# A change to a kernel

A Trainium2 kernel in raw Bass. Each change is traced through the code before it is run; then its result is given, and at the end why.

## The inputs

From the reference program:

~~~python
kernel_name = 'mk_hybrid_d1_jaxref_r8_4b864a'
~~~

The reference program's inputs, by name, type and shape:

~~~text
L0_attn_a_hidden_states: float32 [32, 256, 128]
L0_attn_a_Wq: float32 [128, 128]
L0_attn_a_bq: float32 [128]
L0_attn_a_Wk: float32 [128, 128]
L0_attn_a_bk: float32 [128]
L0_attn_a_Wv: float32 [128, 128]
L0_attn_a_bv: float32 [128]
L0_attn_a_rel_bias: float32 [32, 16]
L0_attn_b_qkv_proj: float32 [384, 128]
L0_attn_b_qkv_bias: float32 [384]
L0_attn_b_out_proj: float32 [128, 128]
L0_attn_b_out_bias: float32 [128]
L0_ffn_sg: float32 [352, 128]
L0_ffn_su: float32 [352, 128]
L0_ffn_sd: float32 [128, 352]
L0_ffn_rg: float32 [7, 352, 128]
L0_ffn_ru: float32 [7, 352, 128]
L0_ffn_rd: float32 [7, 128, 352]
L0_ffn_wr: float32 [7, 128]
L0_ffn_rb: float32 [7]
~~~

## The kernel

This version passes the check below. Parts that the changes do not touch are left out, as marked.

~~~python
import numpy as np
import concourse.bass as bass
from concourse import mybir
F32 = mybir.dt.float32
F32R = mybir.dt.float32r
I32 = mybir.dt.int32
U32 = mybir.dt.uint32
ALU = mybir.AluOpType
ACT = mybir.ActivationFunctionType
AX = mybir.AxisListType
P = 128
BATCH, SEQ, D = 32, 256, 128
HEADS, DH = 16, 8
BUCKETS = 32
EXPERTS, INNER = 8, 352
CHUNK = 512
TOK = CHUNK // P
PASSES = BATCH * SEQ // CHUNK
GROUPS = HEADS // 4
UNITS = 2 * HEADS
TILES = ((0, P), (P, 2 * P), (2 * P, INNER))
FT = len(TILES)
ROUTED = EXPERTS - 1
# ... lines 24 to 28 left out
Z_RING = 4
# ... lines 30 to 38 stand in the diff
SPARE = ROUTED * REGION
ROWS = SPARE + BLOCK
NB = 2 * MOST // BLOCK + ROUTED - 1
LOOPED = 4
X_RING = 4
OUT_ROWS = MOST + BLOCK
# ... lines 45 to 51 stand in the diff
USES = {"A": {"S0": HEADS, "S1": HEADS, "T": UNITS, "O": 2 * 2 * GROUPS, **CHAIN},
        "B": {"S0": 2, "S1": 1, "T": 2, "O": 1 + TOK, **CHAIN}}
# ... lines 54 to 56 left out
C_EOFF = C_TRI + P
# ... lines 58 to 64 stand in the diff
C_ALL = C_SELECT + len(COPIES) * P
def constants():
# ... lines 67 to 76 left out
    for t in range(TOK):
        c[:, C_IDS + t] = t * P + p
# ... lines 79 to 84 stand in the diff
        n = max(SEQ - 1 - x, 0)
# ... lines 86 to 94 left out
    def __init__(self, kind, j, off=0, step=1):
        self.kind, self.j, self.off, self.step = kind, j, off, step
# ... lines 97 to 99 left out
        self.two = (self.number if self.fixed else off) % 2
# ... lines 101 to 104 left out
    def by(self, per, add=0):
# ... lines 106 to 108 left out
    def count(self, per, n):
        before = 0 if self.kind == "A" else PASSES * per["A"]
        return self.by(per[self.kind], CREDIT + before + n)
def same(n):
    return {"A": n, "B": n}
NORM_PARTS, ROUTE_PARTS = 4 + NEWTON, 5
WORK = {
# ... lines 116 to 121 left out
    "turn2": {"pe": 0.5, "act": 0.5}, "begin": {"dve": 1.0, "pe": 0.1, "pool": 0.7},
# ... lines 123 to 130 stand in the diff
    "A": {"first": "longest chain", "experts": 1.0, "hand over": 0.3, "work": {}},
# ... lines 132 to 136 left out
def needs_attention(kind, eng, step, n):
# ... lines 138 to 184 left out
    if step == "norm2":
# ... lines 186 to 192 stand in the diff
        return [("act", "turn2", 0)] if eng == "pe" else [("pe", "logits", 0)]
    if step == "route":
        if eng == "act":
            return [("dve", "route", 1)]
        return [("dve", "route", n - 1) if n else ("dve", "logits", 0)] + ([("act", "route", 1)] if n == 3 else [])
    if step == "twin":
        return []
    if step == "tally":
        return [("dve", "route", ROUTE_PARTS - 1)]
    if step == "rank":
        return [("pool", "tally", 0)] if eng == "pe" else [("pe", "rank", 0)]
    if step == "place":
        return [("dve", "rank", 0), ("pool", "twin", 0)]
    if step == "begin":
        return {"pe": [("dve", "begin", 0)], "dve": [("act", "turn2", 0)], "pool": []}[eng]
    if step == "gate":
        if eng == "pe":
            return [("dve", "gate", n - 1)] if n else [("pe", "begin", 0)]
        if eng == "act":
            return [("pe", "gate", n)] + ([("dve", "up", n - 2)] if n > 1 else [])
        return [("act", "gate", n)]
# ... lines 214 to 226 stand in the diff
        if eng == "pe":
            return [("act", "sum", 0)]
        return [("pe", "end", 0)] if eng == "dve" else [("dve", "end", 0)]
def needs_before(kind, eng, step, n):
    last = NORM_PARTS - 1
    if step in ("turn2", "twin", "keep") and eng in ("pe", "pool"):
# ... lines 233 to 274 left out
def steps_experts():
# ... lines 276 to 288 stand in the diff
        return n == 1
    if eng != "pe" and step in ("bscores", "bmix"):
# ... lines 291 to 305 stand in the diff
    total = {e: [len(l) or 1 for l in left[e]] for e in FLOW}
# ... lines 307 to 318 left out
    before = {t: needs_before(kind, *t) for t in needs}
# ... lines 320 to 322 left out
        earlier = {t: end - shift for t, end in done.items()}
# ... lines 324 to 359 left out
def run_passes(engine, name, attention, experts, blocks, before=lambda: None, after=lambda: None):
    def run(steps, this, following, ahead):
        before()
        for is_expert, step, n in steps[name]:
# ... lines 364 to 370 left out
    for kind in "AB":
# ... lines 372 to 381 left out
class Blk:
    def __init__(self, kind, i, k):
        self.kind, self.i, self.k = kind, i, k
        self.b = i * LOOPED + k
        self.half = "AB".index(kind)
        self.two, self.four = k % 2, k % X_RING
    def step(self, by):
        return Blk(self.kind, self.i, self.k + by)
    def count(self, per, n):
        return self.i * (LOOPED * per) + (CREDIT + (self.half * NB + self.k) * per + n)
# ... lines 392 to 405 stand in the diff
    body(Blk(kind, 0, NB - 1), "last")
# ... lines 407 to 411 left out
def program(nc, x, w_qk, b_qk, w_vvo, b_rows, rel, w_raw, wr, const, out):
    def sb(name, shape, dt=F32):
        return nc.alloc_sbuf_tensor(name, shape, dt)
    cst = sb("cst", [P, C_KEPT])
# ... lines 416 to 419 left out
    bcol = sb("bcol", [P, 2, 2])
# ... lines 421 to 431 stand in the diff
    xn = sb("xn", [P, TOK, D])
    xnT = sb("xnT", [P, CHUNK])
# ... lines 434 to 455 left out
    xf = sb("xf", [P, CHUNK])
# ... lines 457 to 468 left out
    where = sb("where", [P, TOK * 2])
    slots = sb("slots", [P, TOK * 2], I32)
    tot = sb("tot", [1, 8])
    over = sb("over", [1, 8, 16])
# ... lines 473 to 477 left out
    reached = sb("reached", [1, NB, 8])
# ... lines 479 to 493 stand in the diff
    total = sb("total", [P, CHUNK])
# ... lines 495 to 498 left out
    xbh = sb("xbh", [P, 2, CHUNK], F32R)
    xbl = sb("xbl", [P, 2, CHUNK], F32R)
    yo = sb("yo", [P, 2, TOK, D])
    trev = z[0:HEADS, 2, :]
    relb = z[0:BUCKETS, 3, 0:HEADS]
    early = xs[:, :, :, :].rearrange("p r t c -> p (r t c)")
# ... lines 505 to 508 left out
    bank = {n: nc.alloc_psum_tensor(f"bank_{n}", [P, 512], F32) for n in BANKS}
    bank.update(Q0=bank["E0"], Q1=bank["E1"], PY=bank["Y"])
    trev_dram = nc.dram_tensor("trev_dram", [HEADS, 512], F32).ap()
    x2 = nc.dram_tensor("x2", [OUT_ROWS, D], F32).ap()
    w_split = nc.dram_tensor("w_split", [ROUTED, P, WROW], F32).ap()
    sent = nc.dram_tensor("sent", [ROWS, RW], F32).ap()
    summed_in = {"A": x2, "B": out}
    sem = nc.alloc_semaphore
    setup_landed, weights_landed = sem("setup_landed"), sem("weights_landed")
    trev_stored, bias_landed = sem("trev_stored"), sem("bias_landed")
    flipped, bias_ready = sem("flipped"), sem("bias_ready")
    raw_landed, split_stored = [sem(f"raw_landed_{k}") for k in range(2)], sem("split_stored")
# ... lines 521 to 527 stand in the diff
    normed1, kept, qk_cut, exp_done = sem("normed1"), sem("kept"), sem("qk_cut"), sem("exp_done")
    turned, h1_part, normed2 = sem("turned"), sem("h1_part"), sem("normed2")
    gap_ready, e2_ready, routed, vstep = sem("gap_ready"), sem("e2_ready"), sem("routed"), sem("vstep")
    h_routed, stepped = sem("h_routed"), sem("stepped")
    twinned, tallied, slots_ready, scattered = (sem(n) for n in ("twinned", "tallied", "slots_ready", "scattered"))
# ... lines 533 to 547 stand in the diff
        return p.count({k: USES[k][name] for k in "AB"}, n + 1)
# ... lines 549 to 551 left out
    def alone(eng):
        if eng not in passed:
            passed[eng] = sem(f"passed_{len(passed)}")
        eng.sem_inc(passed[eng], 1)
# ... lines 556 to 559 left out
    def high(n):
        return TILES[n][1] - TILES[n][0]
# ... lines 562 to 569 stand in the diff
        return bank[("Y", "S0")[blk.two]]
# ... lines 571 to 575 left out
    def turn_bank(n):
        return bank[("T", "E2")[n % 2]]
    def turned_out(eng, copy, p, n):
# ... lines 579 to 596 stand in the diff
            sp.sem_inc(stored, 16)
            sp.dma_start(relb, rel).then_inc(setup_landed, 16)
            sp.dma_start(hot, const[0:BUCKETS, C_HOT:C_HOT + 512]).then_inc(setup_landed, 16)
            sp.dma_start(cst[:, :], const[:, 0:C_KEPT]).then_inc(setup_landed, 16)
# ... lines 601 to 603 left out
            def load(p):
                sp.wait_ge(normed1, p.count(same(1), 0))
                sp.wait_ge(kept, p.count(same(1), 0))
                if p.kind == "A":
                    src = x[bass.ds(p.by(CHUNK), CHUNK), :].rearrange("(t p) d -> p t d", p=P)
                    sp.dma_start(xin[:, :, :], src).then_inc(x_landed, 16)
# ... lines 610 to 616 stand in the diff
            sp.dma_start(proj[:, :, :, :], w_qk).then_inc(weights_landed, 16)
# ... lines 618 to 626 left out
# ... lines 627 to 641 stand in the diff
            def blocks(kind):
# ... lines 643 to 649 stand in the diff
                    sp.dma_start(sent[bass.ds(at, BLOCK), :].rearrange("(p t) c -> p t c", t=TOK), void[:, :, :]
                                 ).then_inc(tails_stored, 16)
                sp.wait_ge(tails_stored, 16 * ROUTED * (k + 1))
                def body(blk, where):
                    at = sp.value_load(table[0:1, 0, bass.ds(blk.b, 1)], min_val=0, max_val=SPARE)
                    e = sp.value_load(table[0:1, 1, bass.ds(blk.b, 1)], min_val=0, max_val=ROUTED - 1)
                    sp.wait_ge(bx_turned, blk.count(1, 1 - X_RING))
                    alone(sp)
# ... lines 658 to 664 stand in the diff
                    w = w_split[bass.ds(e, 1), :, :].rearrange("a p c -> (a p) c")
                    sp.wait_ge(bup_done, blk.count(FT, -FT))
                    alone(sp)
# ... lines 668 to 674 stand in the diff
                    load(Pass("B", 0))
                    load(Pass("B", 1))
                with sp.Fori(0, PASSES - 2) as i:
# ... lines 678 to 687 stand in the diff
                pool.wait_ge(normed2, p.count(same(1), 0))
                pool.wait_ge(h1F_ready, p.count(same(1), 0))
                alone(pool)
                if p.kind == "A":
                    pool.tensor_copy(h1[:, :, :], xin[:, :, :]).then_inc(kept, 1)
                else:
                    pool.tensor_tensor(h1[:, :, :], xin[:, :, :], spread(bc[:, 2 * P:3 * P], 1, TOK),
                                       ALU.add).then_inc(kept, 1)
            def attention(p, step, n):
                if step == "keep":
                    keep(p)
            def experts(p, step, n):
# ... lines 700 to 707 left out
                elif step == "twin":
# ... lines 709 to 712 left out
                    half = "AB".index(p.kind)
# ... lines 714 to 728 left out
                elif step == "place":
                    pool.wait_ge(routed, p.count(same(1), 1))
                    pool.wait_ge(slots_ready, p.count(same(1), 1))
                    pool.wait_ge(twinned, p.count(same(2), 2))
                    alone(pool)
                    for t in range(TOK):
                        for k in range(2):
                            n = 2 * t + k
# ... lines 737 to 744 stand in the diff
# ... lines 745 to 749 left out
# ... lines 750 to 770 stand in the diff
            pool.tensor_copy(ids[:, :, :], cst[:, C_IDS:C_IDS + 2 * TOK].rearrange("p (k t) -> p k t", k=2)
                             ).then_inc(stepped, 1)
            def attention_but_first(p, step, n):
                if p.kind == "B" or not p.first:
                    attention(p, step, n)
# ... lines 776 to 804 stand in the diff
# ... lines 805 to 808 left out
                if step == "turn1":
                    act.wait_ge(filled["PY"], use(p, "PY", 0))
                    act.activation(xnT[:, :], bank["PY"][:, :], ACT.Copy).then_inc(emptied["PY"], 1)
                elif step == "qk":
                    s, half = f"Q{n}", "AB".index(p.kind)
# ... lines 814 to 836 left out
            def experts(p, step, n):
# ... lines 838 to 844 left out
                elif step == "end":
                    act.wait_ge(emptied["Y"], use(p, "Y", 3))
                    if p.kind == "A":
                        dst = x2[bass.ds(p.by(CHUNK), CHUNK), :].rearrange("(t p) d -> p t d", p=P)
                        act.dma_start(dst, xo[:, :, :]).then_inc(stored, 16)
# ... lines 850 to 852 left out
                elif step == "gate":
                    m = high(n)
                    act.wait_ge(gate_done, p.count(same(FT), n + 1))
# ... lines 856 to 866 stand in the diff
                    act.activation(total[:, :], bank["Y"][:, :], ACT.Copy).then_inc(summed, 1)
# ... lines 868 to 886 stand in the diff
                    act.activation(total[:, :], down_bank(blk)[:, :], ACT.Copy).then_inc(bsummed, 1)
# ... lines 888 to 894 stand in the diff
                    last.then_inc(by_ready, 1)
                def body(blk, where):
                    if where == "first":
                        block_x(blk)
                    tanh(blk, 0)
# ... lines 900 to 913 stand in the diff
                run_blocks(act, kind, body)
            act.wait_ge(setup_dve, 8)
            run_passes(act, "act", attention, experts, blocks)
        @block.vector
# ... lines 918 to 924 stand in the diff
# ... lines 925 to 935 left out
            steps = [0]
            def then(instruction):
                mark(instruction)
                settle()
# ... lines 940 to 1077 left out
            def experts(p, step, n):
                if step == "logits":
                    dve.wait_ge(filled["Y"], use(p, "Y", 1))
                    dve.tensor_tensor(lg[:, :, :], bank["Y"][:, 0:8 * TOK].rearrange("p (t e) -> p t e", t=TOK),
                                      spread(bc[:, 3 * P:3 * P + 8], 1, TOK), ALU.add).then_inc(emptied["Y"], 1)
# ... lines 1083 to 1088 left out
                    dve.tensor_tensor(place[:, :, :], bank["Y"][:, 0:8 * TOK].rearrange("p (t e) -> p t e", t=TOK),
                                      spread(cst[:, C_EOFF:C_EOFF + 8], 1, TOK), ALU.add).then_inc(emptied["Y"], 1)
# ... lines 1091 to 1095 left out
                elif step == "begin":
# ... lines 1097 to 1100 left out
                    dve.tensor_tensor(xl[:, :], xf[:, :], xh[:, :].bitcast(F32), ALU.subtract).then_inc(xl_ready, 1)
                elif step == "gate":
                    m = high(n)
                    dve.wait_ge(th_ready, p.count(same(FT), n + 1))
                    a = th[0:m, n, :]
                    dve.scalar_tensor_tensor(out=a, in0=a, scalar=1.0, in1=product_bank(2 * n)[0:m, :], op0=ALU.add,
                                             op1=ALU.mult).then_inc(a_ready, 1)
                elif step == "up":
# ... lines 1109 to 1119 stand in the diff
                    dve.wait_ge(stored, p.by(16, 16) if p.kind == "A" else p.by(64, 16 * (PASSES + 1)))
                    dve.tensor_tensor(xo[:, :, :], bank["Y"][:, :].rearrange("p (t d) -> p t d", t=TOK), h1F[:, :, :], ALU.add
                                      ).then_inc(emptied["Y"], 1)
            def make_table(kind):
                k = "AB".index(kind)
                dve.wait_ge(tot_ready, 2 * k + 1)
                then(dve.tensor_copy(tot[:, :], bank["T"][0:1, 0:8]))
# ... lines 1127 to 1137 left out
                then(dve.tensor_tensor(moved[:, :, :], reached[:, :, :], spread(delta[:, :], 1, NB), ALU.mult))
                then(dve.tensor_reduce(offs[:, :], moved[:, :, :], AX.X, ALU.add))
# ... lines 1140 to 1145 stand in the diff
                dve.sem_inc(table_ready, 1)
# ... lines 1147 to 1157 stand in the diff
                    dve.wait_ge(bth_ready, blk.count(FT, n + 1))
                    a = th[0:m, n, :]
                    dve.scalar_tensor_tensor(out=a, in0=a, scalar=1.0, in1=in_blocks(q)[0:m, :], op0=ALU.add, op1=ALU.mult
# ... lines 1161 to 1167 stand in the diff
                        block_x(blk)
                    product_of(blk, 0)
# ... lines 1170 to 1178 stand in the diff
        def _(pe):
# ... lines 1180 to 1200 left out
            def attention(p, step, n):
                half = "AB".index(p.kind)
# ... lines 1203 to 1217 left out
                elif step == "spread":
# ... lines 1219 to 1222 left out
                    hi, lo = 2 * m, 2 * m + 1
# ... lines 1224 to 1271 left out
                elif step == "bscores":
# ... lines 1273 to 1280 left out
                    for g in range(GROUPS):
                        c = (t * GROUPS + g) * 32
                        for j in range(4):
                            lo = t * P + 32 * j
# ... lines 1285 to 1315 left out
            def product(dst, high_w, low_w, high_x, low_x, start=True, stop=True):
                pe.matmul(dst, high_w, high_x, start=start, stop=False)
                pe.matmul(dst, high_w, low_x, start=False, stop=False)
                return pe.matmul(dst, low_w, high_x, start=False, stop=stop)
            def experts(p, step, n):
# ... lines 1321 to 1336 left out
                elif step == "begin":
                    pe.wait_ge(xl_ready, p.count(same(1), 1))
                    if p.kind == "A":
                        pe.wait_ge(weights_cut, EXPERTS)
                        pe.wait_ge(void_ready, 3)
                    alone(pe)
                elif step == "gate":
# ... lines 1344 to 1364 stand in the diff
                        last = pe.transpose(bank["Y"][:, t * P:(t + 1) * P], total[:, t * P:(t + 1) * P], ident)
                    last.then_inc(filled["Y"], 1)
            def blocks(kind):
                end = Pass(kind, PASSES - 1)
                for name in HELD:
                    pe.wait_ge(emptied[name], use(end, name, last_use(end, name)))
                pe.wait_ge(h_ready, end.count(same(FT), FT))
                k = "AB".index(kind)
                pe.matmul(bank["T"][:, 0:8], ones[:, :], seen[:, TOK, :], start=True,
                          stop=True).then_inc(tot_ready, 1)
# ... lines 1375 to 1381 stand in the diff
                def gate(blk, n):
                    m, two = high(n), blk.two
                    if n == 0:
                        pe.wait_ge(bxl_ready, blk.count(1, 1))
                        pe.wait_ge(gu_landed[two], 16 * blk.turn_of(2))
                    pe.wait_ge(ba_ready, blk.count(FT, n - 1))
                    hi, lo = gate_up(w_gu[:, two, :], n, 0)
                    product(in_blocks(2 * (3 * blk.k + n))[0:m, :], hi, lo, xbh[:, two, :], xbl[:, two, :]
                            ).then_inc(bgate_done, 1)
                def up(blk, n):
                    m, two = high(n), blk.two
                    pe.wait_ge(bh_ready, blk.count(FT, n - 1))
                    hi, lo = gate_up(w_gu[:, two, :], n, 1)
                    product(in_blocks(2 * (3 * blk.k + n) + 1)[0:m, :], hi, lo, xbh[:, two, :], xbl[:, two, :]
                            ).then_inc(bup_done, 1)
                def down(blk, n):
                    m = high(n)
# ... lines 1399 to 1409 stand in the diff
                    for t in range(TOK):
                        last = pe.transpose(bank["O"][:, t * P:(t + 1) * P], total[:, t * P:(t + 1) * P], ident)
                    last.then_inc(by_turned, 1)
                def body(blk, where):
                    late = None if where == "first" else blk.step(-1)
                    if where == "first":
                        turn_x(blk)
                    gate(blk, 0)
                    up(blk, 0)
                    if where != "last":
                        turn_x(blk.step(1))
# ... lines 1421 to 1429 stand in the diff
                    up(blk, 2)
                    down(blk, 0)
                    if where == "last":
                        down(blk, 1)
                        down(blk, 2)
                        turn_y(blk)
# ... lines 1436 to 1438 left out
def kernel(**inputs):
# ... lines 1440 to 1445 left out
    def weights(g, u, d):
        down = np.zeros((DN, D), np.float32)
# ... lines 1448 to 1468 left out
~~~

## The check

Each version is built for the chip and then run in the instruction-level simulator with its race detector on. The run must end, and the outputs must be finite and agree with the reference within bounds. A version can fail by a data race, a semaphore race, a deadlock, NaN or inf, wrong values, a read of memory that it has not written, or a refusal by the build. The simulator fills memory that was never written with NaN and refuses most reads of bytes that still belong to an earlier tile. The race detector takes semaphore waits and drains, with what follows from them, as order. Queue order serves between TensorE's matmuls and transposes, except in the row-tile case below; on another engine it does not order a compute instruction's write after an earlier compute instruction's read, whatever the distance. It also counts as data races, when nothing orders them, two engines on one PSUM bank and 32-partition quadrant, reads included; two matmuls from different row tiles of one tiling mode into one bank and quadrant; and two Pool instructions in which different Q7 cores both read or both write the same 16 partitions, the cores being counted from each operand's start partition. A wait on an engine's compute instruction covers its earlier compute instructions. Most reads of SBUF or PSUM bytes last written under another tensor's name are refused, padding included.

## Change 1, to the kernel above

~~~diff
--- before.py
+++ after.py
@@ -30,9 +30,9 @@
 PT_RING = 5
 NM_RING = 8
 H_RING = 3
-CUT_RING = 3
 RW = P + 4
 COL_W, COL_ID = P, P + 1
+ADDS = 16 * TOK
 BLOCK = 512
 MOST = BATCH * SEQ
 REGION = MOST + BLOCK
@@ -45,7 +45,7 @@
 VW = DH + 1
 GU = 4 * INNER
 DN = FT * P
-WROW = GU + 2 * DN
+WROW = GU + DN
 RAW = 2 * INNER + DN
 SCALE = float(DH) ** -0.5
 CHAIN = {"Y": 4, "PY": 2, "Q0": 1 + GROUPS, "Q1": 1 + GROUPS}
@@ -58,7 +58,8 @@
 C_IDS = C_EOFF + 8
 C_OVER = C_IDS + 2 * TOK
 C_BLK = C_OVER + 16
-C_BELOW = C_BLK + NB
+C_TURN = C_BLK + NB
+C_BELOW = C_TURN + NB
 C_KEPT = C_HOT = C_BELOW + 64
 C_FLIP = C_HOT + 512
 C_SELECT = C_FLIP + P
@@ -79,6 +80,7 @@
         c[:, C_IDS + TOK + t] = p % 32 * SEQ + t * 4 + p // 32
     c[:, C_OVER:C_OVER + 16] = np.arange(16) * BLOCK
     c[:, C_BLK:C_BLK + NB] = np.arange(NB)
+    c[:, C_TURN:C_TURN + NB] = (np.arange(NB) - 1) // 2
     c[:, C_BELOW:C_BELOW + 64] = (np.arange(8)[None, :] < np.arange(8)[:, None]).reshape(1, 64)
     exact = BUCKETS // 2
     for x in range(2 * SEQ - 1):
@@ -123,8 +125,7 @@
     "logits": {"pe": 1.6, "dve": 0.3}, "route": {"dve": 0.6, "act": 0.1}, "twin": {"pool": 1.2},
     "tally": {"pool": 1.6}, "rank": {"pe": 0.7, "dve": 0.8}, "place": {"pool": 10.0},
     "gate": {"pe": 0.7, "act": 0.5, "dve": 0.6}, "up": {"pe": 0.7, "dve": 0.6},
-    "cut": {"act": 0.55, "pool": 1.25, "dve": 0.6},
-    "down": {"pe": 0.7}, "sum": {"act": 0.5}, "end": {"pe": 0.5, "dve": 0.6, "act": 0.1},
+    "down": {"pe": 0.9}, "sum": {"act": 0.5}, "end": {"pe": 0.5, "dve": 0.6, "act": 0.1},
 }
 FLOW = ("pe", "act", "dve", "pool", "sync")
 RULES = {
@@ -186,7 +187,7 @@
         return [("dve", "norm2", n - 1) if n else ("dve", "context", 2 * GROUPS - 1) if kind == "A"
                 else ("dve", "bout", 0)] \
             + ([("pe", "turn2", 0), ("pool", "place", 0)] if n == NORM_PARTS - 1 else [])
-def needs_experts(low, eng, step, n):
+def needs_experts(eng, step, n):
     if step == "turn2":
         return [] if eng == "pe" else [("pe", "turn2", 0)]
     if step == "logits":
@@ -214,13 +215,9 @@
     if step == "up":
         if eng == "pe":
             return [("dve", "up", n - 1)] if n else [("pe", "begin", 0)]
-        return [("pe", "up", n), ("dve", "gate", n)] + ([(low, "cut", n - H_RING)] if n >= H_RING else [])
-    if step == "cut":
-        if eng == "act":
-            return [("dve", "up", n)] + ([("pe", "down", n - CUT_RING)] if n >= CUT_RING else [])
-        return [("act", "cut", n)]
+        return [("pe", "up", n), ("dve", "gate", n)]
     if step == "down":
-        return [(low, "cut", n)] + ([] if n else [("dve", "rank", 0)])
+        return [("dve", "up", n)] + ([] if n else [("dve", "rank", 0)])
     if step == "sum":
         return [("pe", "down", FT - 1)]
     if step == "end":
@@ -276,13 +273,9 @@
     out = [("turn2", 0), ("begin", 0), ("logits", 0)]
     out += [("route", n) for n in range(ROUTE_PARTS)] + [("twin", 0), ("tally", 0), ("rank", 0), ("place", 0)]
     for i in range(FT):
-        out += [("gate", i), ("up", i), ("cut", i), ("down", i)]
+        out += [("gate", i), ("up", i), ("down", i)]
     return out + [("sum", 0), ("end", 0)]
-def low_engine(with_attention):
-    return "pool" if with_attention else "dve"
-def takes_part(kind, eng, step, n, low):
-    if step == "cut":
-        return eng in ("act", low)
+def takes_part(kind, eng, step, n):
     if eng not in WORK[step]:
         return False
     if eng == "act" and step == "route":
@@ -291,15 +284,14 @@
         return n % 4 == 3
     return True
 def order(kind, attention, experts, rounds=1):
-    low = low_engine(bool(attention))
     left = {e: [] for e in FLOW}
     needs, tail = {}, {}
     for is_expert, steps in ((True, experts), (False, attention)):
         for e in FLOW:
-            mine = [s for s in steps if takes_part(kind, e, *s, low)]
+            mine = [s for s in steps if takes_part(kind, e, *s)]
             left[e].append(mine)
             for s in mine:
-                w = needs_experts(low, e, *s) if is_expert else needs_attention(kind, e, *s)
+                w = needs_experts(e, *s) if is_expert else needs_attention(kind, e, *s)
                 needs[(e,) + s] = w
     needs = {t: [x for x in w if x in needs] for t, w in needs.items()}
     users = {t: [] for t in needs}
@@ -392,14 +384,15 @@
     def turn_of(self, ring):
         j = self.k % ring
         return self.i * (LOOPED // ring) + (self.k // ring + 1 + self.half * ((NB - j + ring - 1) // ring))
-    def sums(self, n):
-        return self.i * (LOOPED * 16 * TOK) + 16 * TOK * (self.half * NB + self.k + n)
+    def sums(self):
+        j = self.k % 2
+        return self.i * (LOOPED // 2 * ADDS) + (self.k // 2 + 1 + self.half * ((NB - j + 1) // 2)) * ADDS
     def has_before(self, n):
         return self.half > 0 or self.k > n
 def run_blocks(engine, kind, body):
     body(Blk(kind, 0, 0), "first")
     for k in range(1, LOOPED + 1):
-        body(Blk(kind, 0, k), "middle")
+        body(Blk(kind, 0, k), "early" if k <= 3 else "middle")
     with engine.Fori(0, (NB - 2) // LOOPED - 1) as i:
         for k in range(LOOPED + 1, 2 * LOOPED + 1):
             body(Blk(kind, i, k), "middle")
@@ -421,11 +414,11 @@
     bc = sb("bc", [P, 3 * P + 8])
     router = sb("router", [P, 8])
     ones = sb("ones", [P, P])
-    w_here = sb("w_here", [P, WROW], F32R)
-    w_ring = sb("w_ring", [P, 2 * WROW], F32R)
-    w_gu = w_ring[:, 0:2 * GU].rearrange("p (k c) -> p k c", k=2)
-    w_dn = w_ring[:, 2 * GU:2 * WROW].rearrange("p (k c) -> p k c", k=2)
-    split = w_ring[:, 0:WROW]
+    here_gu = sb("here_gu", [P, GU], F32R)
+    here_dn = sb("here_dn", [P, DN])
+    w_gu = sb("w_gu", [P, 2, GU], F32R)
+    w_dn = sb("w_dn", [P, 2, DN])
+    cut_gu, cut_dn = w_gu[:, 0, :], w_dn[:, 0, :]
     big = sb("big", [P, HEADS * 3 * P])
     bias_a = big[:, :].rearrange("p (h y) -> p h y", h=HEADS)
     xin = sb("xin", [P, TOK, D])
@@ -479,15 +472,14 @@
     moved = sb("moved", [1, NB, 8])
     offs = sb("offs", [1, NB])
     whose = sb("whose", [1, NB])
-    table = sb("table", [1, 3, NB], I32)
+    table = sb("table", [1, 4, NB], I32)
+    due = sb("due", [1, 2, NB])
     maxb = sb("maxb", [P, 4, HEADS])
     ctxb = big[:, 0:CHUNK].rearrange("p (t d) -> p t d", t=TOK)
     ctxT = big[:, CHUNK:2 * CHUNK]
     B_BANKS = (("S0", 0), ("S1", 0), ("T", 0), ("O", 0))
     xh = sb("xh", [P, CHUNK], F32R)
     xl = sb("xl", [P, CHUNK], F32R)
-    hid_hi = sb("hid_hi", [P, CUT_RING, CHUNK], F32R)
-    hid_lo = sb("hid_lo", [P, CUT_RING, CHUNK], F32R)
     both = sb("both", [P, 2 * H_RING, CHUNK])
     th, hid = both[:, 0:H_RING, :], both[:, H_RING:2 * H_RING, :]
     raw = both[:, :, :].rearrange("p r c -> p (r c)")[:, 0:2 * RAW].rearrange("p (k c) -> p k c", k=2)
@@ -521,7 +513,7 @@
     void_ready, void_stored = sem("void_ready"), sem("void_stored")
     x_landed, stored = sem("x_landed"), sem("stored")
     setup_dve, setup_pe = sem("setup_dve"), sem("setup_pe")
-    halved, high_cut, shared_cut, weights_cut = (sem(n) for n in ("halved", "high_cut", "shared_cut", "weights_cut"))
+    high_cut, weights_cut = sem("high_cut"), sem("weights_cut")
     HELD = ("S0", "S1", "T", "O", "Y", "PY", "Q0", "Q1")
     filled = {n: sem(f"filled_{n}") for n in HELD}
     emptied = {n: sem(f"emptied_{n}") for n in HELD}
@@ -533,15 +525,15 @@
     pstep, tot_ready, table_ready, tails_stored = (sem(n) for n in ("pstep", "tot_ready", "table_ready", "tails_stored"))
     rows_landed = [sem(f"rows_landed_{k}") for k in range(X_RING)]
     gu_landed, dn_landed = ([sem(f"{n}_landed_{k}") for k in range(2)] for n in ("gu", "dn"))
-    bx_turned, bxf_ready, bxh_ready, bxl_ready = (sem(n) for n in ("bx_turned", "bxf_ready", "bxh_ready", "bxl_ready"))
+    bx_turned, bxh_ready, bxl_ready = (sem(n) for n in ("bx_turned", "bxh_ready", "bxl_ready"))
     bgate_done, bup_done, bdown_done = (sem(n) for n in ("bgate_done", "bup_done", "bdown_done"))
-    bth_ready, ba_ready, bh_ready, bhi_ready = (sem(n) for n in ("bth_ready", "ba_ready", "bh_ready", "bhi_ready"))
-    blo_ready = [sem(f"blo_ready_{n}") for n in range(FT)]
-    bsummed, by_turned, by_ready, added = (sem(n) for n in ("bsummed", "by_turned", "by_ready", "added"))
+    bth_ready, ba_ready, bh_ready = (sem(n) for n in ("bth_ready", "ba_ready", "bh_ready"))
+    bsummed, by_turned, by_ready = (sem(n) for n in ("bsummed", "by_turned", "by_ready"))
+    added = [sem(f"added_{n}") for n in range(2)]
     xh_ready, xl_ready, h1F_ready = sem("xh_ready"), sem("xl_ready"), sem("h1F_ready")
     gate_done, up_done = sem("gate_done"), sem("up_done")
     th_ready, a_ready, h_ready = sem("th_ready"), sem("a_ready"), sem("h_ready")
-    hh_ready, hl_ready, down_done = sem("hh_ready"), sem("hl_ready"), sem("down_done")
+    down_done = sem("down_done")
     summed = sem("summed")
     PASS_SCORES = {"A": UNITS, "B": TOK}
     def use(p, name, n):
@@ -562,8 +554,6 @@
     def gate_up(buf, n, j):
         lo = 2 * j * INNER
         return buf[:, lo + TILES[n][0]:lo + TILES[n][1]], buf[:, lo + INNER + TILES[n][0]:lo + INNER + TILES[n][1]]
-    def down_of(buf, n):
-        return buf[0:high(n), n * P:(n + 1) * P], buf[0:high(n), DN + n * P:DN + (n + 1) * P]
     def in_blocks(m):
         return bank[("E0", "E1", "E2", "S1")[m % 4]]
     def down_bank(blk):
@@ -579,18 +569,6 @@
         eng.wait_ge(filled["T"], use(p, "T", n))
         eng.wait_ge(filled["O"], use(p, "O", 2 * ((n - PT_RING) // 4)))
         copy(probT[:, n % PT_RING, :], turn_bank(n)[:, :]).then_inc(emptied["T"], 1)
-    def cut_low(eng, p, n):
-        eng.wait_ge(hh_ready, p.count(same(FT), n + 1))
-        eng.wait_ge(down_done, p.count(same(FT), n + 1 - CUT_RING))
-        m = high(n)
-        eng.tensor_tensor(hid_lo[0:m, n % CUT_RING, :], hid[0:m, n % H_RING, :],
-                          hid_hi[0:m, n % CUT_RING, :].bitcast(F32), ALU.subtract).then_inc(hl_ready, 1)
-    def block_low(eng, blk, n):
-        m = high(n)
-        eng.wait_ge(bhi_ready, blk.count(FT, n + 1))
-        eng.wait_ge(bdown_done, blk.count(FT, n + 1 - FT))
-        eng.tensor_tensor(hid_lo[0:m, n, :], hid[0:m, n, :], hid_hi[0:m, n, :].bitcast(F32),
-                          ALU.subtract).then_inc(blo_ready[n], 1)
     with nc.Block() as block:
         @block.sync
         def _(sp):
@@ -610,7 +588,8 @@
                     return
                 if p.first:
                     sp.wait_ge(stored, 16 * (PASSES + 1))
-                    sp.wait_ge(added, 16 * TOK * NB)
+                    for n in range(2):
+                        sp.wait_ge(added[n], ADDS * NB // 2)
                 for j in range(4):
                     sp.dma_start(xin[32 * j:32 * j + 32, :, :], positions(x2[0:MOST, :], p.by(1), j)).then_inc(x_landed, 16)
             load(Pass("A", 0))
@@ -627,15 +606,18 @@
             skewed = bass.AP(trev_dram.tensor, trev_dram.offset, [[1, P], [512, HEADS], [1, 3 * P]])
             sp.dma_start(bias_a, skewed).then_inc(bias_landed, 16)
             load(Pass("A", 1))
+            def store_split(e):
+                sp.dma_start(w_split[e, :, 0:GU], cut_gu.bitcast(F32)).then_inc(split_stored, 16)
+                sp.dma_start(w_split[e, :, GU:WROW], cut_dn).then_inc(split_stored, 16)
             for e in range(EXPERTS):
                 if e >= 2:
                     sp.wait_ge(weights_cut, e - 1)
                 if e >= 3:
-                    sp.dma_start(w_split[e - 3, :, :], split[:, :].bitcast(F32)).then_inc(split_stored, 16)
+                    store_split(e - 3)
                 sp.dma_start(raw[:, e % 2, :], w_raw[e, :, :]).then_inc(raw_landed[e % 2], 16)
             for e in (ROUTED - 1, ROUTED):
                 sp.wait_ge(weights_cut, e + 1)
-                sp.dma_start(w_split[e - 1, :, :], split[:, :].bitcast(F32)).then_inc(split_stored, 16)
+                store_split(e - 1)
             sp.wait_ge(void_ready, 3)
             sp.dma_start(sent[SPARE:SPARE + BLOCK, :].rearrange("(p t) c -> p t c", t=TOK), void[:, :, :]
                          ).then_inc(void_stored, 16)
@@ -643,7 +625,7 @@
                 k = "AB".index(kind)
                 sp.wait_ge(table_ready, k + 1)
                 sp.wait_ge(void_stored, 16)
-                sp.wait_ge(split_stored, 16 * ROUTED)
+                sp.wait_ge(split_stored, 32 * ROUTED)
                 sp.wait_ge(scattered, 16 * 2 * TOK * PASSES * (k + 1))
                 for e in range(ROUTED):
                     at = sp.value_load(table[0:1, 2, e:e + 1], min_val=0, max_val=SPARE - BLOCK)
@@ -658,7 +640,7 @@
                     sp.wait_ge(by_ready, blk.count(1, 1 - X_RING))
                     alone(sp)
                     if blk.has_before(X_RING - 1):
-                        sp.wait_ge(added, blk.sums(1 - X_RING))
+                        sp.wait_ge(added[blk.two], blk.step(-X_RING).sums())
                     alone(sp)
                     sp.dma_start(xs[:, blk.four, :, :], sent[bass.ds(at, BLOCK), :].rearrange("(p t) c -> p t c", t=TOK)
                                  ).then_inc(rows_landed[blk.four], 16)
@@ -668,7 +650,7 @@
                     sp.dma_start(w_gu[:, blk.two, :].bitcast(F32), w[:, 0:GU]).then_inc(gu_landed[blk.two], 16)
                     sp.wait_ge(bdown_done, blk.count(FT, -FT))
                     alone(sp)
-                    sp.dma_start(w_dn[:, blk.two, :].bitcast(F32), w[:, GU:WROW]).then_inc(dn_landed[blk.two], 16)
+                    sp.dma_start(w_dn[:, blk.two, :], w[:, GU:WROW]).then_inc(dn_landed[blk.two], 16)
                 run_blocks(sp, kind, body)
             for kind in "AB":
                 if kind == "B":
@@ -678,10 +660,11 @@
                     load(Pass(kind, i, 2))
                 blocks(kind)
             sp.wait_ge(stored, 16 * (1 + PASSES + 4 * PASSES))
-            sp.wait_ge(added, 16 * TOK * 2 * NB)
+            for n in range(2):
+                sp.wait_ge(added[n], ADDS * NB)
         @block.gpsimd
         def _(pool):
-            for s in (kept, hl_ready, h1F_ready, stepped, twinned, tallied, slots_ready, pstep, *blo_ready):
+            for s in (kept, h1F_ready, stepped, twinned, tallied, slots_ready, pstep):
                 pool.sem_inc(s, CREDIT)
             def keep(p):
                 pool.wait_ge(x_landed, landed(p))
@@ -737,8 +720,6 @@
                             pool.indirect_dma_start(
                                 out=sent, out_offset=bass.IndirectOffsetOnAxis(ap=slots[:, n:n + 1], axis=0),
                                 in_=rows[:, k, t, :], in_offset=None).then_inc(scattered, 16)
-                elif step == "cut":
-                    cut_low(pool, p, n)
             first = Pass("A", 0)
             keep(first)
             pool.memset(ones[:, :], 1.0).then_inc(void_ready, 1)
@@ -750,21 +731,18 @@
             for e in range(EXPERTS):
                 pool.wait_ge(raw_landed[e % 2], 16 * (e // 2 + 1))
                 if e >= 2:
-                    pool.wait_ge(split_stored, 16 * (e - 1))
-                r, dst = raw[:, e % 2, :], split if e else w_here
-                pool.tensor_scalar(r[:, 2 * INNER:RAW], r[:, 2 * INNER:RAW], 0.5, None, ALU.mult).then_inc(halved, 1)
-                pool.wait_ge(halved, e + 1)
+                    pool.wait_ge(split_stored, 32 * (e - 1))
+                r = raw[:, e % 2, :]
+                gu, dn = (cut_gu, cut_dn) if e else (here_gu[:, :], here_dn[:, :])
                 for j in range(2):
-                    a = slice(j * INNER, (j + 1) * INNER)
-                    pool.tensor_copy(dst[:, 2 * j * INNER:(2 * j + 1) * INNER], r[:, a]).then_inc(high_cut, 1)
-                pool.tensor_copy(dst[:, GU:GU + DN], r[:, 2 * INNER:RAW]).then_inc(high_cut, 1)
-                pool.wait_ge(high_cut, 3 * (e + 1))
+                    pool.tensor_copy(gu[:, 2 * j * INNER:(2 * j + 1) * INNER], r[:, j * INNER:(j + 1) * INNER]
+                                     ).then_inc(high_cut, 1)
+                pool.wait_ge(high_cut, 2 * (e + 1))
                 for j in range(2):
-                    a, hi = slice(j * INNER, (j + 1) * INNER), slice(2 * j * INNER, (2 * j + 1) * INNER)
-                    pool.tensor_tensor(dst[:, (2 * j + 1) * INNER:(2 * j + 2) * INNER], r[:, a],
-                                       dst[:, hi].bitcast(F32), ALU.subtract)
-                pool.tensor_tensor(dst[:, GU + DN:WROW], r[:, 2 * INNER:RAW], dst[:, GU:GU + DN].bitcast(F32),
-                                   ALU.subtract).then_inc(weights_cut, 1)
+                    hi = slice(2 * j * INNER, (2 * j + 1) * INNER)
+                    pool.tensor_tensor(gu[:, (2 * j + 1) * INNER:(2 * j + 2) * INNER], r[:, j * INNER:(j + 1) * INNER],
+                                       gu[:, hi].bitcast(F32), ALU.subtract)
+                pool.tensor_scalar(dn, r[:, 2 * INNER:RAW], 0.5, None, ALU.mult).then_inc(weights_cut, 1)
             pool.wait_ge(weights_cut, EXPERTS)
             pool.wait_ge(weights_landed, 5 * 16)
             pool.wait_ge(setup_landed, 5 * 16)
@@ -776,29 +754,34 @@
             def blocks(kind):
                 k = "AB".index(kind)
                 pool.wait_ge(stored, 16 * (1 + PASSES) if kind == "A" else 16 * (1 + PASSES + 4 * PASSES))
+                pool.wait_ge(table_ready, k + 1)
                 def body(blk, where):
-                    block_low(pool, blk, 0)
                     if where != "first":
-                        add_up(blk.step(-1))
+                        add_up(blk.step(-1), where == "early")
                     if where == "last":
-                        add_up(blk)
-                def add_up(blk):
+                        add_up(blk, False)
+                def add_up(blk, early):
+                    last = blk.step(-1)
+                    if not early:
+                        others = pool.value_load(table[0:1, 3, bass.ds(blk.b, 1)], min_val=ADDS,
+                                                 max_val=ADDS * NB)
+                        pool.wait_ge(added[last.two], others)
+                        alone(pool)
+                    elif blk.has_before(0):
+                        pool.wait_ge(added[last.two], last.sums())
                     pool.wait_ge(by_ready, blk.count(1, 1))
-                    if blk.has_before(0):
-                        pool.wait_ge(added, blk.sums(0))
                     alone(pool)
                     for t in range(TOK):
                         pool.indirect_dma_start(
                             out=summed_in[kind], out_offset=bass.IndirectOffsetOnAxis(
                                 ap=xs_int[:, blk.four, t, COL_ID:COL_ID + 1], axis=0),
-                            in_=yo[:, blk.two, t, :], in_offset=None, compute_op=ALU.add).then_inc(added, 16)
+                            in_=yo[:, blk.two, t, :], in_offset=None, compute_op=ALU.add).then_inc(added[blk.two], 16)
                 run_blocks(pool, kind, body)
                 pool.memset(seen[:, TOK, :], 0.0).then_inc(tot_ready, 1)
             run_passes(pool, "pool", attention_but_first, experts, blocks)
         @block.scalar
         def _(act):
-            for s in (exp_done, th_ready, hh_ready, e2_ready, summed, bxf_ready, bth_ready, bhi_ready, bsummed,
-                      by_ready):
+            for s in (exp_done, th_ready, e2_ready, summed, bxh_ready, bth_ready, bsummed, by_ready):
                 act.sem_inc(s, CREDIT)
             def attention(p, step, n):
                 if step == "scores" and n == 0 and p.first:
@@ -856,11 +839,6 @@
                     act.wait_ge(h_ready, p.count(same(FT), n + 1 - H_RING))
                     act.activation(th[0:m, n, :], product_bank(2 * n)[0:m, :], ACT.Tanh, scale=0.5
                                    ).then_inc(th_ready, 1)
-                elif step == "cut":
-                    m = high(n)
-                    act.wait_ge(h_ready, p.count(same(FT), n + 1))
-                    act.wait_ge(down_done, p.count(same(FT), n + 1 - CUT_RING))
-                    act.activation(hid_hi[0:m, n, :], hid[0:m, n, :], ACT.Copy).then_inc(hh_ready, 1)
                 elif step == "sum":
                     act.wait_ge(down_done, p.count(same(FT), FT))
                     act.wait_ge(filled["Y"], use(p, "Y", -1))
@@ -868,19 +846,14 @@
             def blocks(kind):
                 def block_x(blk):
                     act.wait_ge(bx_turned, blk.count(1, 1))
-                    act.wait_ge(bxl_ready, blk.count(1, 0))
-                    act.activation(xf[:, :], bank["T"][:, :], ACT.Copy).then_inc(bxf_ready, 1)
+                    act.wait_ge(bup_done, blk.count(FT, -FT))
+                    act.activation(xbh[:, blk.two, :], bank["T"][:, :], ACT.Copy).then_inc(bxh_ready, 1)
                 def tanh(blk, n):
                     m = high(n)
                     act.wait_ge(bgate_done, blk.count(FT, n + 1))
                     act.wait_ge(bh_ready, blk.count(FT, n + 1 - H_RING))
                     act.activation(th[0:m, n, :], in_blocks(2 * (3 * blk.k + n))[0:m, :], ACT.Tanh, scale=0.5
                                    ).then_inc(bth_ready, 1)
-                def high_part(blk, n):
-                    m = high(n)
-                    act.wait_ge(bh_ready, blk.count(FT, n + 1))
-                    act.wait_ge(bdown_done, blk.count(FT, n + 1 - FT))
-                    act.activation(hid_hi[0:m, n, :], hid[0:m, n, :], ACT.Copy).then_inc(bhi_ready, 1)
                 def block_sum(blk):
                     act.wait_ge(bdown_done, blk.count(FT, FT))
                     act.wait_ge(by_turned, blk.count(1, 0))
@@ -888,7 +861,7 @@
                 def weigh(blk):
                     act.wait_ge(by_turned, blk.count(1, 1))
                     if blk.has_before(1):
-                        act.wait_ge(added, blk.sums(-1))
+                        act.wait_ge(added[blk.two], blk.step(-2).sums())
                     for t in range(TOK):
                         last = act.activation(yo[:, blk.two, t, :], bank["O"][:, t * P:(t + 1) * P], ACT.Copy,
                                               scale=xs[:, blk.four, t, COL_W:COL_W + 1])
@@ -900,14 +873,11 @@
                     if where != "last":
                         block_x(blk.step(1))
                     tanh(blk, 1)
-                    high_part(blk, 0)
-                    high_part(blk, 1)
                     if where != "first":
                         block_sum(blk.step(-1))
                     tanh(blk, 2)
                     if where != "first":
                         weigh(blk.step(-1))
-                    high_part(blk, 2)
                     if where == "last":
                         block_sum(blk)
                         weigh(blk)
@@ -918,7 +888,7 @@
         def _(dve):
             for s in (*emptied.values(), normed1, qk_cut,
                       turned, h1_part, normed2, gap_ready, routed, h_routed, xh_ready, xl_ready,
-                      a_ready, h_ready, bxh_ready, bxl_ready, ba_ready, bh_ready):
+                      a_ready, h_ready, bxl_ready, ba_ready, bh_ready):
                 dve.sem_inc(s, CREDIT)
             dve.memset(bc[:, 3 * P + 7:3 * P + 8], -FAR).then_inc(setup_dve, 1)
             dve.memset(router[:, 7:8], 0.0).then_inc(setup_dve, 1)
@@ -1109,11 +1079,9 @@
                     m = high(n)
                     dve.wait_ge(a_ready, p.count(same(FT), n + 1))
                     dve.wait_ge(up_done, p.count(same(FT), n + 1))
-                    dve.wait_ge(hl_ready, p.count(same(FT), n + 1 - H_RING))
+                    dve.wait_ge(down_done, p.count(same(FT), n + 1 - H_RING))
                     dve.tensor_tensor(hid[0:m, n, :], th[0:m, n, :], product_bank(2 * n + 1)[0:m, :], ALU.mult
                                       ).then_inc(h_ready, 1)
-                elif step == "cut":
-                    cut_low(dve, p, n)
                 elif step == "end":
                     dve.wait_ge(filled["Y"], use(p, "Y", 3))
                     dve.wait_ge(h1F_ready, p.count(same(1), 1))
@@ -1140,6 +1108,11 @@
                 then(dve.scalar_tensor_tensor(out=offs[:, :], in0=cst[0:1, C_BLK:C_BLK + NB], scalar=float(BLOCK),
                                               in1=offs[:, :], op0=ALU.mult, op1=ALU.add))
                 then(dve.tensor_reduce(whose[:, :], reached[:, :, 1:8], AX.X, ALU.add))
+                then(dve.tensor_tensor(due[:, 0, 1:NB], whose[:, 1:NB], whose[:, 0:NB - 1], ALU.is_gt))
+                then(dve.scalar_tensor_tensor(out=due[:, 0, 1:NB], in0=whose[:, 1:NB], scalar=float(ROUTED), in1=due[:, 0, 1:NB],
+                                              op0=ALU.is_ge, op1=ALU.max))
+                then(dve.tensor_tensor(due[:, 1, 1:NB], due[:, 0, 1:NB], cst[0:1, C_TURN + 1:C_TURN + NB], ALU.add))
+                dve.tensor_scalar(table[:, 3, 1:NB], due[:, 1, 1:NB], float(k * NB // 2), ADDS, ALU.add, ALU.mult)
                 dve.tensor_scalar(table[:, 0, :], offs[:, :], float(SPARE), None, ALU.min)
                 dve.tensor_scalar(table[:, 1, :], whose[:, :], float(ROUTED - 1), None, ALU.min)
                 then(dve.tensor_tensor(table[:, 2, 0:8], tot[:, :], cst[0:1, C_EOFF:C_EOFF + 8], ALU.add))
@@ -1147,11 +1120,8 @@
             def blocks(kind):
                 make_table(kind)
                 def block_x(blk):
-                    dve.wait_ge(bxf_ready, blk.count(1, 1))
-                    dve.wait_ge(bup_done, blk.count(FT, -FT))
-                    dve.tensor_copy(xbh[:, blk.two, :], xf[:, :]).then_inc(bxh_ready, 1)
                     dve.wait_ge(bxh_ready, blk.count(1, 1))
-                    dve.tensor_tensor(xbl[:, blk.two, :], xf[:, :], xbh[:, blk.two, :].bitcast(F32), ALU.subtract
+                    dve.tensor_tensor(xbl[:, blk.two, :], bank["T"][:, :], xbh[:, blk.two, :].bitcast(F32), ALU.subtract
                                       ).then_inc(bxl_ready, 1)
                 def product_of(blk, n):
                     m, q = high(n), 2 * (3 * blk.k + n)
@@ -1161,7 +1131,7 @@
                                              ).then_inc(ba_ready, 1)
                     dve.wait_ge(ba_ready, blk.count(FT, n + 1))
                     dve.wait_ge(bup_done, blk.count(FT, n + 1))
-                    dve.wait_ge(blo_ready[n], blk.count(1, 0))
+                    dve.wait_ge(bdown_done, blk.count(FT, n + 1 - FT))
                     dve.tensor_tensor(hid[0:m, n, :], a, in_blocks(q + 1)[0:m, :], ALU.mult).then_inc(bh_ready, 1)
                 def body(blk, where):
                     if where == "first":
@@ -1170,9 +1140,7 @@
                     if where != "last":
                         block_x(blk.step(1))
                     product_of(blk, 1)
-                    block_low(dve, blk, 1)
                     product_of(blk, 2)
-                    block_low(dve, blk, 2)
                 run_blocks(dve, kind, body)
             run_passes(dve, "dve", attention, experts, blocks, count_afresh, settle)
         @block.tensor
@@ -1344,21 +1312,21 @@
                     pe.wait_ge(a_ready, p.count(same(FT), n))
                     if n == 0:
                         pe.wait_ge(emptied["Q0"], use(p.next(1) or p, "Q0", GROUPS))
-                    (hi, lo), m = gate_up(w_here, n, 0), high(n)
+                    (hi, lo), m = gate_up(here_gu, n, 0), high(n)
                     product(product_bank(2 * n)[0:m, :], hi, lo, xh[:, :], xl[:, :]).then_inc(gate_done, 1)
                 elif step == "up":
                     pe.wait_ge(h_ready, p.count(same(FT), n))
                     if n == 0:
                         pe.wait_ge(emptied["Q1"], use(p.next(1) or p, "Q1", GROUPS))
-                    (hi, lo), m = gate_up(w_here, n, 1), high(n)
+                    (hi, lo), m = gate_up(here_gu, n, 1), high(n)
                     product(product_bank(2 * n + 1)[0:m, :], hi, lo, xh[:, :], xl[:, :]).then_inc(up_done, 1)
                 elif step == "down":
-                    pe.wait_ge(hl_ready, p.count(same(FT), n + 1))
+                    pe.wait_ge(h_ready, p.count(same(FT), n + 1))
                     if n == 0:
                         pe.wait_ge(emptied["Y"], use(p, "Y", 2))
-                    (hi, lo), m = down_of(w_here[:, GU:WROW], n), high(n)
-                    product(bank["Y"][:, :], hi, lo, hid_hi[0:m, n, :], hid_lo[0:m, n, :], start=(n == 0),
-                            stop=(n == FT - 1)).then_inc(down_done, 1)
+                    m = high(n)
+                    pe.matmul(bank["Y"][:, :], here_dn[0:m, n * P:(n + 1) * P], hid[0:m, n, :], start=(n == 0),
+                              stop=(n == FT - 1)).then_inc(down_done, 1)
                 elif step == "end":
                     pe.wait_ge(summed, p.count(same(1), 1))
                     for t in range(TOK):
@@ -1375,7 +1343,7 @@
                 pe.wait_ge(table_ready, k + 1)
                 def turn_x(blk):
                     pe.wait_ge(rows_landed[blk.four], 16 * blk.turn_of(X_RING))
-                    pe.wait_ge(bxf_ready, blk.count(1, 0))
+                    pe.wait_ge(bxl_ready, blk.count(1, 0))
                     for t in range(TOK):
                         last = pe.transpose(bank["T"][:, t * P:(t + 1) * P], xs[:, blk.four, t, 0:D], ident)
                     last.then_inc(bx_turned, 1)
@@ -1399,11 +1367,9 @@
                     if n == 0:
                         pe.wait_ge(dn_landed[blk.two], 16 * blk.turn_of(2))
                         pe.wait_ge(bsummed, blk.count(1, -1))
-                    pe.wait_ge(blo_ready[n], blk.count(1, 1))
-                    lo = n * P
-                    product(down_bank(blk)[:, :], w_dn[0:m, blk.two, lo:lo + P], w_dn[0:m, blk.two, DN + lo:DN + lo + P],
-                            hid_hi[0:m, n, :], hid_lo[0:m, n, :], start=(n == 0), stop=(n == FT - 1)
-                            ).then_inc(bdown_done, 1)
+                    pe.wait_ge(bh_ready, blk.count(FT, n + 1))
+                    pe.matmul(down_bank(blk)[:, :], w_dn[0:m, blk.two, n * P:(n + 1) * P], hid[0:m, n, :],
+                              start=(n == 0), stop=(n == FT - 1)).then_inc(bdown_done, 1)
                 def turn_y(blk):
                     pe.wait_ge(bsummed, blk.count(1, 1))
                     pe.wait_ge(by_ready, blk.count(1, 0))
@@ -1421,9 +1387,8 @@
                     gate(blk, 1)
                     if late:
                         down(late, 1)
+                        down(late, 2)
                     up(blk, 1)
-                    if late:
-                        down(late, 2)
                     gate(blk, 2)
                     if late:
                         turn_y(late)
~~~

### Trace

1. Hunks in order.
- Constants: `CUT_RING` goes, `ADDS = 64`, `WROW = GU + DN` = 1792, a column group `C_TURN` holds `(b-1)//2`.
- Scheduler: the "cut" step goes; "down" needs `("dve","up",n)`.
- `Blk.sums()` counts per parity; blocks 1 to 3 are "early".
- Buffers: `here_gu`, `w_gu` (F32R), `here_dn`, `w_dn` (F32), `table` with 4 rows, `due`; `hid_hi`, `hid_lo` go.
- Semaphores: `added[0..1]`; `bxf_ready`, `bhi_ready`, `blo_ready`, `hh_ready`, `hl_ready`, `halved`, `shared_cut` go.
- Sync: two stores per expert, `split_stored` by 32, `added` waits by parity.
- Pool: new weight cut; `add_up` waits on a value read from `table` row 3.
- Act: `block_x` writes `xbh` from bank T; `weigh` waits on `added[two]`.
- DVE: `hid` writes wait on `down_done` or `bdown_done`; row 3 is built; `xbl` reads bank T.
- PE: one fp32 down matmul on `hid`; `turn_x` waits on `bxl_ready`; `down(late, 2)` moves ahead of `up(blk, 1)`.

2. Counts. NB = 16384/512 + 7 − 1 = 38. Each block adds 4 × 16 = 64 to `added[two]`, with 19 blocks per parity per half. `sums()` at k=0, half A, is 64. At k=−1, half B, it is (−1+1+19)·64 = 1216, all odd blocks of A. `ADDS * NB // 2` = 1216 and `ADDS * NB` = 2432 match. Sync's `step(-4).sums()` at k=4 names block 0 (64), at k=5 block 1 (64 on `added[1]`); both slots of `xs` are the ones reloaded. `weigh(2)` waits for block 0, which read `yo[:, 0]`.

3. Weight cut. Pool rewrites `cut_gu`, `cut_dn` for e ≥ 2 after `split_stored >= 32*(e-1)`: e=2 waits for both stores of expert 0 of `w_split`, issued after `weights_cut >= 2`. The next pair needs `weights_cut >= 3`, which follows that wait, so 32 has one meaning. `weights_cut` rides on the last Pool instruction and covers the two subtractions. Columns 704:1088 of `raw` fill `dn` (384 wide) entirely. Block loads into slot 0 follow `split_stored >= 224`. PE's `begin` waits `weights_cut >= 8` before `here_dn` is read.

4. Bank T in blocks. `turn_x(b+1)` waits `bxl_ready >= count(1,0)`, DVE's read for block b, which followed `bxh_ready` from Act's read. Act and DVE therefore never overlap on T, which matters since the Trainium skill, PSUM — Partial Sum Buffer, counts read against read as a collision. Act's write of `xbh[two]` waits `bup_done >= count(FT,-FT)`, the last up of block b−2; DVE's `xbl[two]` write inherits it through `bxh_ready`. DVE has one PSUM input. The credit of `bxh_ready` moved to Act, its incrementer. Is F32R legal as Act's output? The removed lines wrote `hid_hi` (F32R) by `act.activation(..., ACT.Copy)`; the source is now PSUM, which Act may read in any dtype. The `tot` read of T precedes `table_ready`, which PE waits for.

5. `hid`. DVE writes `hid[n]` for block b after `bdown_done >= 3b + n − 2`, that is down(b−1, n). Can that close a cycle? PE order: gate0, up0, turn_x, gate1, down(late,1), down(late,2), up1, gate2, turn_y, up2, down(blk,0). `gate(b,1)` waits `ba_ready` for (b,0)−ish counts 3b; `up(b,1)` waits `bh_ready >= 3b`, the last product of b−1; `up(b,2)` waits for hid(b,0), which needs down(b−1,0), issued in the previous body; `down(b,0)` likewise. hid(b,1) needs down(b−1,1) and up(b,1), both earlier in PE order than down(b,1). No cycle. In passes `down_done >= 3p + n − 2` is the previous pass's same tile. `product` already multiplies plain operands only as F32R, but the Trainium skill, TensorE: Matmul & The Clock Gate, gives a moving size of 128×512 for all dtypes; both operands are F32, with m = 128, 128, 96 rows. Precision does not drop.

6. Row 3 of `table`. It holds (due_b + (b−1)//2 + 19k)·64. Block b−1's `sums()` is ((b−1)//2 + 1 + 19k)·64. So due=1 waits for block b−1, due=0 for block b−3. Which blocks read it? `early` covers `add_up` of blocks 0, 1, 2; body 4 handles block 3: minimum (0+1)·64 = 64 = `min_val`. Block 37, half B: (1+18+19)·64 = 2432 = `max_val`. Columns 0 of `due` and row 3 are never read. The dependent DVE steps use `then`; the row 3 write is covered by the later `then` before `table_ready`, which Pool now waits for. Rewriting `table` for B follows all passes of B, which need Pool's steps after its blocks of A.

7. Overlapping adds. With due=0, blocks b−1 and b share an expert below 7. A token reaches one expert once per `slots` entry, so real rows differ. Padding rows from `void`: only an expert's last block holds them, unless its count is a multiple of 512; b−1 is then full of real rows. For `whose >= 7`, `is_ge` forces due=1, so spare blocks serialise. How `void` ids are set is left out. What of block b−2, possibly of another expert? No line in `add_up(b)` waits on `added[b.two]`. But `by_ready >= count(1,1)` comes from `weigh(b)`, which waits `added[two] >= step(-2).sums()` whenever k > 1 or half B. That orders b after b−2, and everything older by the chain. The Trainium skill, DMA: Bandwidth & Descriptors, warns that an accumulate beside another access of the same bytes loses writes; disjoint rows avoid it. Whether the detector tracks an indirect destination by row or by whole tensor is in no printed line; the four adds inside one block are unordered with each other already and hit distinct rows.

8. Can a wait on `added[j]` be met by different increments? With due=0 Pool waits for b−3 while b−1's increments may arrive on the same semaphore. Block b−1 was issued only after `by_ready(b−1)`, which follows Act's wait for b−3's full count. So the value is reached by b−3 alone, before any of b−1's increments. Sync's wait for b−4: block b−2's adds follow Act's wait at the same value. Act's wait for b−2: block b's adds follow it. Every waited value is a full multiple of 64 with a barrier behind it.

9. Removed waits. `block_low(pool, blk, 0)` paced Pool; `add_up` still waits `by_ready`. Sync's wait was block b−4 complete before and is still. `xf` is no longer used in blocks. Space shrinks: `hid_hi`, `hid_lo` and a third of each down weight go. `C_TURN` lies below `C_KEPT`, so it is loaded. The I32 output resembles the neighbouring row 0 write; values up to 2432 are exact.

10. Weighing. No certain fault was found. The riskiest new access is the add of block b in flight with block b−1's into `summed_in`, closed by `due` through `pool.wait_ge(added[last.two], others)` and, for b−2, by Act's wait in `weigh`. The remaining risks are the detector's view of those adds and the register-valued wait. The forecast is a pass.

Verdict before the run: it passes the check (chance of passing: 66 in 100).

### Result

The version passed the check. It also gave the right result on a Trainium2 chip.

## Why change 1 passed

A near version failed with a data race:

~~~text
RaceCondition: Single-core race (core 0)
READ(x2) without proper synchronization with prior op WRITE(x2) that updates added_1 to 1104, but this READ only waited on added_1 >= 1088. Both are SDMA packets (numbered per (queue, engine) ring, over the whole run, in the order their producers registered them): prior is packet #268 on SWDGE queue 0 (qPoolDynamic) engine 0; current is packet #272 on SWDGE queue 0 (qPoolDynamic) engine 0: same ring (engine 0), but no packet from #268 up to (not including) #272 carries DMB, and a bit on the later packet itself orders nothing before it. Remedy: DMB on the earlier packet (or one between them) if [cut]
[cut]
~~~

From that version to this one:

~~~diff
--- before.py
+++ after.py
@@ -1110,4 +1110,6 @@
                 then(dve.tensor_reduce(whose[:, :], reached[:, :, 1:8], AX.X, ALU.add))
                 then(dve.tensor_tensor(due[:, 0, 1:NB], whose[:, 1:NB], whose[:, 0:NB - 1], ALU.is_gt))
+                then(dve.scalar_tensor_tensor(out=due[:, 0, 1:NB], in0=whose[:, 1:NB], scalar=float(ROUTED), in1=due[:, 0, 1:NB],
+                                              op0=ALU.is_ge, op1=ALU.max))
                 then(dve.tensor_tensor(due[:, 1, 1:NB], due[:, 0, 1:NB], cst[0:1, C_TURN + 1:C_TURN + NB], ALU.add))
                 dve.tensor_scalar(table[:, 3, 1:NB], due[:, 1, 1:NB], float(k * NB // 2), ADDS, ALU.add, ALU.mult)
~~~

The riskiest place is `add_up`, where block b's accumulating DMAs into `summed_in` may fly beside block b−1's. The Trainium skill, DMA: Bandwidth & Descriptors, gives the rule: an accumulate reads its destination and writes it later, so another write to those bytes in between is lost, and a shared ring does not order a read or a write after an earlier write. Row 3 of `table` holds (due + (b−1)//2 + 19k)·64; due=1 waits for block b−1, due=0 only for b−3.

`is_gt` raises due only where `whose` grows. Past the last expert `whose` stops growing, and `offs` is clamped to `SPARE`, so such blocks likely all load the same `void` rows and add to the same destinations. The line `op0=ALU.is_ge, op1=ALU.max` against `float(ROUTED)` forces due=1 there.

The near version lacks that line. Its message has a read of `x2` that waited for `added_1 >= 1088`, which is (0+17)·64: block 36 of half A with due=0. The prior write brings `added_1` to 1104 = 1088+16, the first add of block 35, whose full count is 1152. The packets lie four apart, matching `TOK` adds per block; the block numbers are inferred from the counts. With the line, block 36 waits for 1152. Message and skill page agree.

The trace in hindsight. Step 7 decided it: "`is_ge` forces due=1, so spare blocks serialise", with step 6's count of row 3.

Step 9 is false in "a third of each down weight go": `WROW = GU + 2 * DN` became `GU + DN`, so half of each down weight goes, 384 of 768 columns. Step 5 is loose in "(b,0)−ish counts 3b": `ba_ready` at 3b is the last tile of block b−1, and (b,0) is 3b+1. Neither changes the verdict.

Step 7 rested on left-out lines for the `void` ids; the PE order of step 5 is printed, with `down(blk, 0)` after `up(blk, 2)` in each body. The pass settles the detector doubt: adds of neighbouring blocks in flight are accepted where rows differ, while the near version's overlap was flagged. The register-valued wait, Act's F32R write and the fp32 matmul built and ran.

To carry over. When a change lets neighbouring accumulating DMAs overlap on the ground that their indices differ, check the padding and spare blocks too, since clamped offsets can give them the same destination rows. Evaluate the computed wait value for the last blocks by hand.
